# A change to a kernel

A Trainium2 kernel in raw Bass for eight cores. Each change is traced through the code before it is run; then its result is given, and at the end why.

## The inputs

From the reference program:

~~~python
kernel_name = 'mk_prb_d1_jaxref_1024_de68ec'
def setup_inputs(seed: int = 0):
    np.random.seed(seed)
    _w = jnp.asarray
    def _L0_attn_setup():
        import jax, jax.numpy as jnp
        import numpy as np
        DIM = 1024
        EPS = 1e-12
        def _rmsnorm(x, gamma):
            norm = jnp.sqrt(jnp.sum(x * x, axis=-1, keepdims=True))
            scale = jnp.asarray(np.sqrt(x.shape[-1]), x.dtype)
            return x / jnp.maximum(norm, EPS) * scale * gamma
        key = jax.random.key(seed)
        k1, k2, k3 = jax.random.split(key, 3)
        b, n, d = (2, 4096, DIM)
        x = jax.random.normal(k1, (b, n, d), dtype=jnp.float32)
        w_qkva = jax.random.normal(k2, (3 * d, d), dtype=jnp.float32) * (1.0 / np.sqrt(d))
        gamma = jnp.ones((d,), dtype=jnp.float32)
        return {'x': x, 'gamma': gamma, 'w_qkva': w_qkva}
    _L0_attn_in = _L0_attn_setup()
    def _L0_ffn_setup():
        import jax, jax.numpy as jnp
        import numpy as np
        LN_EPS = 1e-05
        def layernorm(x, g, b):
            mu = jnp.mean(x, axis=-1, keepdims=True)
            var = jnp.mean((x - mu) ** 2, axis=-1, keepdims=True)
            return (x - mu) * jax.lax.rsqrt(var + LN_EPS) * g + b
        def act_quant_fake(x):
            scale = 127.0 / jnp.clip(jnp.max(jnp.abs(x), axis=-1, keepdims=True), 1e-05)
            return jnp.clip(jnp.round(x * scale), -128.0, 127.0) / scale
        def weight_quant_fake(w):
            scale = 1.0 / jnp.clip(jnp.mean(jnp.abs(w)), 1e-05)
            return jnp.clip(jnp.round(w * scale), -1.0, 1.0) / scale
        def bitlinear(x, w, b):
            dqx = act_quant_fake(x)
            dqw = weight_quant_fake(w)
            return jnp.einsum('btd,hd->bth', dqx, dqw) + b
        key = jax.random.key(seed)
        ks = jax.random.split(key, 5)
        B, T, D, H = (8, 4096, 1024, 4096)
        return {'x': jax.random.normal(ks[0], (B, T, D), dtype=jnp.float32), 'ln1_g': jnp.ones((D,), jnp.float32), 'ln1_b': jnp.zeros((D,), jnp.float32), 'w1': jax.random.normal(ks[1], (H, D), dtype=jnp.float32) * (1.0 / np.sqrt(D)), 'b1': jax.random.normal(ks[2], (H,), dtype=jnp.float32) * 0.02, 'ln2_g': jnp.ones((H,), jnp.float32), 'ln2_b': jnp.zeros((H,), jnp.float32), 'w2': jax.random.normal(ks[3], (D, H), dtype=jnp.float32) * (1.0 / np.sqrt(H)), 'b2': jax.random.normal(ks[4], (D,), jnp.float32) * 0.02}
    _L0_ffn_in = _L0_ffn_setup()
    _d = {
        "L0_attn_x": _L0_attn_in["x"],
        "L0_attn_gamma": _L0_attn_in["gamma"],
        "L0_attn_w_qkva": _L0_attn_in["w_qkva"],
        "L0_ffn_ln1_g": _L0_ffn_in["ln1_g"],
        "L0_ffn_ln1_b": _L0_ffn_in["ln1_b"],
        "L0_ffn_w1": _L0_ffn_in["w1"],
        "L0_ffn_b1": _L0_ffn_in["b1"],
        "L0_ffn_ln2_g": _L0_ffn_in["ln2_g"],
        "L0_ffn_ln2_b": _L0_ffn_in["ln2_b"],
        "L0_ffn_w2": _L0_ffn_in["w2"],
        "L0_ffn_b2": _L0_ffn_in["b2"],
    }
    _x0 = _d["L0_attn_x"]
    _d["L0_attn_x"] = jax.random.normal(jax.random.fold_in(jax.random.key(seed), 1), (8, 4096, 1024), dtype=_x0.dtype)
    del _x0
    return _d
~~~

## The kernel

This version passes the check below.

~~~python
import ml_dtypes
import numpy as np
from contextlib import ExitStack
import concourse.bass as bass
import concourse.mybir as mybir
from concourse.mybir import AluOpType as A, ActivationFunctionType as ACT
from concourse.bass_utils import run_bass_kernel_spmd
F32 = mybir.dt.float32
BF16 = mybir.dt.bfloat16
FP16 = mybir.dt.float16
FP8 = mybir.dt.float8e4
I32 = mybir.dt.int32
AX = mybir.AxisListType.X
N_CORES = 8
SEQ = 4096
D = 1024
H = 4096
NG = 8
NTL = 32
NSLOT = 64
MAGIC = 12582912.0
HALF = 1536.0
SEED = float(0x5F3759DF - 0x80000000)
GUARD = 1e-24 / 1024.0
NWQ = 24
NBUF = 16
def job(j):
    if j < 32:
        b = j % 16
        return "sum", 0, j, b, (2 if b < 8 else 1) + j // 16 + 1, j
    t = j - 32
    if t < 64:
        if t < 8:
            r, a = t, None
        elif t < 56:
            r, a = (8 + (t - 8) // 2, None) if t % 2 else (None, (t - 8) // 2)
        else:
            r, a = None, 24 + t - 56
        if r is None:
            return "sum", 1, a, a % 8, 4 + a // 8 + 1, 32 + a
        if r < 16:
            return "round", 0, 16 + r, r, 4 if r < 8 else 3, r
        return "round", 0, r - 16, 8 + r % 8, 3 + (r - 16) // 8 + 1, r
    q = j - 96
    if q < 8:
        return "round", 1, 24 + q, q, 8, 32 + q
    m = q - 8
    return "round", 1, m, m if m < 8 else m % 4, 9 if m < 8 else 10 + (m - 8) // 4, 32 + q
def job_slot(j):
    if j < 32:
        return 7 + j * 13 // 32
    if j < 96:
        return 22 + (j - 32) * 24 // 64
    return 48 + (j - 96) * 15 // 32
SUM_SLOT = (20, 46)
TURN = 10
WQ_DVE = (0, 1, 3, 4, 6, 7, 9, 10, 12, 15, 16, 18, 21, 22)
WQ_ACT = (2, 5, 8, 11, 13, 14, 17, 19, 20, 23)
def build_program():
    nc = bass.Bass("TRN2", target_bir_lowering=False)
    x_h = nc.dram_tensor("x", [SEQ, D], F32, kind="ExternalInput").ap()
    wq_h = nc.dram_tensor("wq", [NWQ, 128, D], F32, kind="ExternalInput").ap()
    w1_h = nc.dram_tensor("w1", [32, 128, D], F32, kind="ExternalInput").ap()
    w2_h = nc.dram_tensor("w2", [32, 128, D], F32, kind="ExternalInput").ap()
    gam_h = nc.dram_tensor("gamma", [128, 8], F32, kind="ExternalInput").ap()
    b2_h = nc.dram_tensor("b2", [128, 8], F32, kind="ExternalInput").ap()
    g1_h = nc.dram_tensor("ln1g", [128, D], F32, kind="ExternalInput").ap()
    bl1_h = nc.dram_tensor("ln1b", [128, D], F32, kind="ExternalInput").ap()
    b1_h = nc.dram_tensor("b1", [4, D], F32, kind="ExternalInput").ap()
    g2_h = nc.dram_tensor("ln2g", [128, H], F32, kind="ExternalInput").ap()
    bl2_h = nc.dram_tensor("ln2b", [128, H], F32, kind="ExternalInput").ap()
    out_h = nc.dram_tensor("out", [SEQ, D], F32, kind="ExternalOutput").ap()
    at_h = nc.dram_tensor("at_scr", [D, SEQ], BF16, kind="Internal").ap()
    ident_h = nc.inline_tensor(np.eye(128, dtype=ml_dtypes.bfloat16), name="identc").ap()
    rows = lambda h, n: h[128 * n:128 * (n + 1), :]
    with ExitStack() as outer:
        SEM = lambda name: outer.enter_context(nc.semaphore(name))
        SB = lambda *aa: outer.enter_context(nc.sbuf_tensor(*aa))
        s_const = SEM("s_const")
        s_kload = SEM("s_kload")
        s_xh = [SEM(f"s_xh{r}") for r in range(4)]
        s_xl = [SEM(f"s_xl{r}") for r in range(4)]
        s_wl = [SEM(f"s_wl{b}") for b in range(NBUF)]
        s_g1l = SEM("s_g1l")
        s_xr = SEM("s_xr")
        s_tr = SEM("s_tr")
        s_xe = SEM("s_xe")
        s_mma = SEM("s_mma")
        s_mmk = SEM("s_mmk")
        s_mmq = SEM("s_mmq")
        s_sig = SEM("s_sig")
        s_scan = SEM("s_scan")
        s_mul = SEM("s_mul")
        s_atb = SEM("s_atb")
        s_ats = [SEM("s_ats0"), SEM("s_ats1")]
        s_wqd = SEM("s_wqd")
        s_wqa = SEM("s_wqa")
        s_wabs = SEM("s_wabs")
        s_wrnd = SEM("s_wrnd")
        s_wsgn = SEM("s_wsgn")
        s_wred = SEM("s_wred")
        s_mean = SEM("s_mean")
        s_msc = SEM("s_msc")
        s_l1x = SEM("s_l1x")
        s_vd = SEM("s_vd")
        s_r1 = SEM("s_r1")
        s_q1 = SEM("s_q1")
        s_xf = [SEM("s_xf0"), SEM("s_xf1")]
        s_m1 = SEM("s_m1")
        s_gel = SEM("s_gel")
        s_sq = SEM("s_sq")
        s_h1f = SEM("s_h1f")
        s_vsc = SEM("s_vsc")
        s_r2 = SEM("s_r2")
        s_q2 = SEM("s_q2")
        s_qt = [SEM(f"s_qt{c}") for c in range(4)]
        s_m2 = SEM("s_m2")
        s_of = SEM("s_of")
        s_atl = [SEM("s_atl0"), SEM("s_atl1")]
        s_xa = SEM("s_xa")
        s_mh = SEM("s_mh")
        s_last = SEM("s_last")
        s_xo = [SEM(f"s_xo{r}") for r in range(4)]
        s_acc = [SEM("s_acc0"), SEM("s_acc1")]
        s_g2l = SEM("s_g2l")
        s_bl2 = SEM("s_bl2")
        W1T = SB("w1t", [128, 8, H], FP8)
        W2F = SB("w2f", [128, 8, D], F32)
        W2T = W2F[:, :, :].bitcast(FP8).rearrange("p a (b e) -> p (a b) e", e=D)
        XB = SB("xb", [128, 4, D], F32)
        U1 = SB("u1", [128, 2, D], F32)
        QX1 = SB("qx1", [128, 2, 1152], BF16)
        XF1 = SB("xf1", [128, 2, 9, 128], BF16)
        G1 = SB("g1", [128, D], F32)
        BL1 = SB("bl1", [128, D], F32)
        B1R = SB("b1r", [128, D], BF16)
        CST = SB("cst", [128, 3], F32)
        SW = SB("sw", [128, 4], F32)
        ST_MU = SB("st_mu", [128, 32], F32)
        ST_E = SB("st_e", [128, 32], F32)
        ST_S1 = SB("st_s1", [128, 32], F32)
        ST_D1 = SB("st_d1", [128, 32], F32)
        TL = SB("tl", [128, 4], F32)
        GT = SB("gt", [128, 2, 2, 4], F32)
        TA = SB("ta", [128, 16], F32)
        ST_S2 = SB("st_s2", [128, 2], F32)
        ST_D2 = SB("st_d2", [128, 4], F32)
        def x_ready(e, n):
            if n < 4:
                e.wait_ge(s_xh[n], 16 * 9)
            else:
                e.wait_ge(s_xl[n % 4], 16 * (n // 4))
        def ln1_scales(v, n):
            r = n % 2
            x_ready(v, n)
            if n >= 2:
                v.wait_ge(s_q1, n - 1)
            else:
                v.wait_ge(s_wsgn, 46)
            v.scalar_tensor_tensor(U1[:, r, :], XB[:, n % 4, :], ST_MU[:, n:n + 1], G1[:, :],
                                   A.subtract, A.mult).then_inc(s_l1x, 1)
            v.drain()
            v.scalar_tensor_tensor(U1[:, r, :], U1[:, r, :], ST_E[:, n:n + 1], BL1[:, :], A.mult, A.add)
            v.drain()
            v.reduce_max(TL[:, 0:1], U1[:, r, :], axis=AX, apply_absolute_value=True)
            v.drain()
            v.tensor_scalar(TL[:, 1:2], TL[:, 0:1], 1e-5, 1.0 / 127.0, A.max, A.mult)
            v.drain()
            v.reciprocal(ST_S1[:, n:n + 1], TL[:, 1:2])
            v.tensor_scalar(ST_D1[:, n:n + 1], TL[:, 1:2], SW[:, 1:2], None, A.mult)
            v.drain().then_inc(s_vd, 1)
        def ln1_quant(v, n):
            r = n % 2
            if n >= 2:
                v.wait_ge(s_xf[r], 16 * (n // 2))
            else:
                v.wait_ge(s_tr, 31 + n)
            v.tensor_scalar(QX1[:, r, 1024:1152:32], ST_S1[:, n:n + 1].to_broadcast([128, 4]), SW[:, 0:1], None,
                            A.mult)
            v.wait_ge(s_r1, n + 1)
            v.tensor_scalar(QX1[:, r, 0:1024], U1[:, r, :], -MAGIC, None, A.add)
            v.drain().then_inc(s_q1, 1)
        def act_r1(sc, n):
            r = n % 2
            sc.wait_ge(s_vd, n + 1)
            sc.activation(U1[:, r, :], U1[:, r, :], ACT.Identity, bias=CST[:, 0:1],
                          scale=ST_S1[:, n:n + 1]).then_inc(s_r1, 1)
        def sp_xf(sync, n):
            r = n % 2
            sync.wait_ge(s_q1, n + 1)
            if n >= 2:
                sync.wait_ge(s_m1, 4 * (n - 1))
            sync.dma_start_transpose(XF1[:, r, :, :], QX1[:, r, :]).then_inc(s_xf[r], 16)
        with ExitStack() as stA:
            S = lambda *aa: stA.enter_context(nc.sbuf_tensor(*aa))
            WST = S("wst", [128, 4, D], F32)
            WQT = S("wqt", [128, NWQ, 8, 128], BF16)
            XRF = S("xrf", [128, 2, 8, 512], BF16)
            AF = S("af", [128, 2, 512], F32)
            KS = S("ks", [128, 2, 512], F32)
            ATB = S("atb", [128, 2, 4, 512], BF16)
            IDENT = S("ident", [128, 128], BF16)
            ONES = S("ones", [128, 128], F32)
            GAM = S("gam", [128, 8], F32)
            B2C = S("b2c", [128, 8], F32)
            STATE = S("state", [128, 8], F32)
            BNS = S("bns", [128, 12], F32)
            MV = S("mv", [128, 4, 2], F32)
            P12 = S("p12", [128, 12], F32)
            H12 = S("h12", [128, 12], F32)
            Y12 = S("y12", [128, 12], F32)
            T12 = S("t12", [128, 12], F32)
            CA = S("ca", [128, 8], F32)
            CB = S("cb", [128, 8], F32)
            WS = S("ws", [128, 64], F32)
            WRED = S("wred", [128, 2], F32)
            SCR = S("scr", [128, 1], F32)
            PS = [stA.enter_context(nc.psum_tensor(f"pa{b}", [128, 512], F32)) for b in range(6)]
            PT = stA.enter_context(nc.psum_tensor("pt", [128, 2, D], BF16))
            PM = PS[2]
            buf = ([WST[:, b, :] for b in range(4)] + [U1[:, 0, :], U1[:, 1, :], G1[:, :], BL1[:, :]]
                   + [W2F[:, b, :] for b in range(8)])
            def a_gpsimd(g):
                def wait_wq(K):
                    if K in WQ_DVE:
                        g.wait_ge(s_wqd, WQ_DVE.index(K) + 1)
                    else:
                        g.wait_ge(s_wqa, WQ_ACT.index(K) + 1)
                def load_w(h, c, b):
                    g.dma_start(buf[b], h[c, :, :]).then_inc(s_wl[b], 16)
                g.wait_ge(s_xh[1], 16)
                for c in range(NWQ):
                    if c >= 16:
                        wait_wq(c - 16)
                    load_w(wq_h, c, c % 16)
                for c in range(32):
                    b = c % 16
                    if c >= 16:
                        g.wait_ge(s_wabs, c - 16 + 1)
                    else:
                        wait_wq(16 + c if c < 8 else c)
                    load_w(w1_h, c, b)
                def load_a(a):
                    if a < 8:
                        g.wait_ge(s_wsgn, a + 1)
                    else:
                        g.wait_ge(s_wabs, 32 + a - 8 + 1)
                    load_w(w2_h, a, a % 8)
                for a in range(8):
                    load_a(a)
                for i in range(16):
                    load_a(8 + i)
                    g.wait_ge(s_wsgn, 8 + i + 1)
                    load_w(w1_h, i, 8 + i % 8)
                for a in range(24, 32):
                    load_a(a)
                for m in range(24):
                    if m < 12:
                        g.wait_ge(s_wsgn, 32 + m + 1)
                    else:
                        g.wait_ge(s_wsgn, 32 + m + 4 + 1)
                    load_w(w2_h, m, m if m < 8 else m % 4)
                    if m == 17:
                        g.wait_ge(s_mmq, NSLOT - 8)
                        g.dma_start(G2[:, :], g2_h[:, :]).then_inc(s_g2l, 16)
                    if m == 13:
                        for c in range(4):
                            g.dma_start(B1R[32 * c:32 * c + 1, :], b1_h[c:c + 1, :]).then_inc(s_g1l, 16)
                        g.dma_start(G1[:, :], g1_h[:, :]).then_inc(s_g1l, 16)
                        g.dma_start(BL1[:, :], bl1_h[:, :]).then_inc(s_g1l, 16)
            def a_sync(sync):
                def load_x(m):
                    sync.dma_start(XB[:, m % 4, :], rows(x_h, m % NTL)).then_inc(s_xh[m % 4], 16)
                for m in range(4):
                    load_x(m)
                sync.dma_start(GAM[:, :], gam_h[:, :]).then_inc(s_kload, 16)
                sync.dma_start(B2C[:, :], b2_h[:, :]).then_inc(s_kload, 16)
                sync.dma_start(IDENT[:, :], ident_h[:, :]).then_inc(s_kload, 16)
                def load_group(gr):
                    for m in range(4 * gr, 4 * gr + 4):
                        sync.wait_ge(s_xr, m - 3)
                        load_x(m)
                def at_store(f):
                    i, h = divmod(f, 2)
                    sync.wait_ge(s_atb, 4 * (f + 1))
                    sync.dma_start(
                        at_h[512 * h:512 * (h + 1), 512 * i:512 * (i + 1)].rearrange("(j p) t -> p j t", p=128),
                        ATB[:, f % 2, :, :]).then_inc(s_ats[f % 2], 16)
                load_group(1)
                for i in range(NG - 1):
                    at_store(2 * i)
                    load_group(i + 2)
                    at_store(2 * i + 1)
                at_store(2 * NG - 2)
                sp_xf(sync, 0)
                sp_xf(sync, 1)
                at_store(2 * NG - 1)
            def a_vector(v):
                v.memset(CST[:, 0:1], MAGIC)
                v.memset(CST[:, 1:2], -MAGIC)
                v.memset(CST[:, 2:3], HALF)
                v.memset(ONES[:, :], 1.0)
                v.memset(STATE[:, :], 0.0)
                v.memset(QX1[:, :, 1024:1152], 0.0)
                v.drain().then_inc(s_const, 1)
                def stats_tile(m):
                    v.wait_ge(s_xh[m % 4], 16 * (m // 4 + 1))
                    v.bn_stats(BNS[:, 0:6], XB[:, m % 4, 0:512])
                    v.bn_stats(BNS[:, 6:12], XB[:, m % 4, 512:1024])
                    v.drain()
                    v.bn_aggr(MV[:, m % 4, :], BNS[:, :])
                    v.drain()
                def stats_head(gr):
                    c0 = 4 * gr
                    mean, var = MV[:, :, 0], MV[:, :, 1]
                    v.tensor_scalar(P12[:, 0:4], var, 1e-5, None, A.add)
                    v.tensor_copy(ST_MU[:, c0:c0 + 4], mean)
                    v.drain()
                    v.reciprocal(T12[:, 0:4], P12[:, 0:4])
                    v.drain()
                    v.tensor_tensor(T12[:, 4:8], var, T12[:, 0:4], A.mult)
                    v.drain()
                    v.tensor_scalar(P12[:, 4:8], T12[:, 4:8], 1e-5, None, A.add)
                    v.tensor_scalar(P12[:, 8:12], T12[:, 4:8], GUARD, None, A.max)
                    v.drain()
                    v.tensor_scalar(H12[:, :], P12[:, :], 0.5, None, A.mult)
                    v.tensor_scalar(T12[:, :].bitcast(I32), P12[:, :].bitcast(I32), 1, None, A.logical_shift_right)
                    v.drain()
                    v.tensor_scalar(Y12[:, :].bitcast(I32), T12[:, :].bitcast(I32), -1.0, SEED, A.mult, A.add)
                    v.drain()
                def stats_tail(gr):
                    c0 = 4 * gr
                    p0 = 4 * (gr % 2)
                    mean = MV[:, :, 0]
                    for _ in range(3):
                        v.tensor_tensor(T12[:, :], Y12[:, :], Y12[:, :], A.mult)
                        v.drain()
                        v.tensor_tensor(T12[:, :], T12[:, :], H12[:, :], A.mult)
                        v.drain()
                        v.scalar_tensor_tensor(Y12[:, :], T12[:, :], 1.5, Y12[:, :], A.subtract, A.mult)
                        v.drain()
                    v.tensor_tensor(CA[:, p0:p0 + 4], Y12[:, 0:4], Y12[:, 8:12], A.mult)
                    v.tensor_tensor(ST_E[:, c0:c0 + 4], Y12[:, 0:4], Y12[:, 4:8], A.mult)
                    v.drain()
                    v.scalar_tensor_tensor(CB[:, p0:p0 + 4], mean, -1.0, CA[:, p0:p0 + 4], A.mult, A.mult)
                    v.drain()
                def norm(m):
                    gr, s = divmod(m, 4)
                    c = 4 * (gr % 2) + s
                    if m >= 2:
                        v.wait_ge(s_tr, m - 1)
                    v.tensor_scalar(QX1[:, m % 2, 0:1024], XB[:, m % 4, :], CA[:, c:c + 1], CB[:, c:c + 1],
                                    A.mult, A.add).then_inc(s_xr, 1)
                def wq_item(K):
                    b = K % 16
                    v.wait_ge(s_wl[b], 16 * (K // 16 + 1))
                    v.tensor_tensor(
                        WQT[:, K, :, :], buf[b].rearrange("p (c e) -> p c e", c=8),
                        GAM[:, :].unsqueeze(2).to_broadcast([128, 8, 128]), A.mult).then_inc(s_wqd, 1)
                def round_item(j):
                    kind, w, c, b, loads, o = job(j)
                    v.wait_ge(s_wl[b], 16 * loads)
                    v.tensor_scalar(buf[b], buf[b], SW[:, 2 * w:2 * w + 1], MAGIC, A.mult, A.add).then_inc(s_wrnd, 1)
                def mean_sum(w):
                    v.wait_ge(s_wabs, 32 * (w + 1))
                    v.reduce_sum(WRED[:, w:w + 1], WS[:, 32 * w:32 * (w + 1)], axis=AX).then_inc(s_wred, 1)
                def mean_scale(w):
                    v.wait_ge(s_mean, w + 1)
                    v.tensor_scalar(SW[:, 2 * w + 1:2 * w + 2], PM[:, w:w + 1], 1.0 / (4096.0 * 1024.0), 1e-5,
                                    A.mult, A.max).then_inc(s_msc, 1)
                    v.drain()
                    v.reciprocal(SW[:, 2 * w:2 * w + 1], SW[:, 2 * w + 1:2 * w + 2])
                    v.drain()
                for m in range(4):
                    stats_tile(m)
                stats_head(0)
                stats_tail(0)
                for m in range(4):
                    norm(m)
                v.wait_ge(s_kload, 48)
                for K in WQ_DVE[0:6]:
                    wq_item(K)
                for s in range(NSLOT):
                    i, j = divmod(s, 8)
                    m0 = 4 * (i + 1)
                    if s == 7:
                        norm(m0 + 2)
                        norm(m0 + 3)
                    if 1 <= i < NG - 1 and j == 6:
                        norm(m0 + 3)
                    for k in range(128):
                        if k < 96 and job_slot(k) == s and job(k)[0] == "round":
                            round_item(k)
                    v.wait_ge(s_sig, s + 1)
                    v.wait_ge(s_mmk, s + 1)
                    v.tensor_tensor_scan(KS[:, s % 2, :], AF[:, s % 2, :], PS[3 * (s % 2) + 1][:, :],
                                         STATE[:, j:j + 1], A.mult, A.add).then_inc(s_scan, 1)
                    v.drain()
                    v.wait_ge(s_mmq, s + 1)
                    v.tensor_tensor(AF[:, s % 2, :], PS[3 * (s % 2) + 2][:, :], KS[:, s % 2, :],
                                    A.mult).then_inc(s_mul, 1)
                    v.tensor_copy(STATE[:, j:j + 1], KS[:, s % 2, 511:512])
                    for k in range(96, 128):
                        if job_slot(k) == s:
                            round_item(k)
                    if i == 0:
                        if j <= 3:
                            for K in WQ_DVE[6:]:
                                if K // 3 == j + 3:
                                    wq_item(K)
                            stats_tile(m0 + j)
                        if j == 4:
                            stats_head(1)
                            stats_tail(1)
                            norm(m0)
                            norm(m0 + 1)
                            wq_item(21)
                            wq_item(22)
                    elif i + 1 < NG:
                        if j <= 1:
                            stats_tile(m0 + 2 * j)
                            stats_tile(m0 + 2 * j + 1)
                        if j == 2:
                            stats_head(i + 1)
                        if j == 3:
                            stats_tail(i + 1)
                            norm(m0)
                            norm(m0 + 1)
                        if j == 5:
                            norm(m0 + 2)
                    for w in range(2):
                        if s == SUM_SLOT[w]:
                            mean_sum(w)
                        if s == SUM_SLOT[w] + 1:
                            mean_scale(w)
                    if s == 60 or s == 61:
                        ln1_quant(v, s - 60)
                    if s == 58 or s == 59:
                        if s == 58:
                            v.wait_ge(s_g1l, 16 * 6)
                        ln1_scales(v, s - 58)
            def a_scalar(sc):
                sc.wait_ge(s_const, 1)
                sc.activation(SCR[:, :], CST[:, 0:1], ACT.Sigmoid)
                sc.wait_ge(s_kload, 48)
                def xr_out(m):
                    gr, s = divmod(m, 4)
                    sc.wait_ge(s_tr, m + 1)
                    sc.activation(XRF[:, gr % 2, :, 128 * s:128 * (s + 1)],
                                  PT[:, m % 2, :].rearrange("p (c e) -> p c e", c=8), ACT.Identity).then_inc(s_xe, 1)
                def atb(s):
                    j = s % 8
                    f = s // 4
                    sc.wait_ge(s_mul, s + 1)
                    if f >= 2:
                        sc.wait_ge(s_ats[f % 2], 16 * (f // 2))
                    sc.activation(ATB[:, f % 2, s % 4, :], AF[:, s % 2, :], ACT.Identity,
                                  bias=B2C[:, j:j + 1]).then_inc(s_atb, 1)
                def wq_act(K):
                    b = K % 16
                    sc.wait_ge(s_wl[b], 16 * (K // 16 + 1))
                    for c in range(8):
                        a = sc.activation(WQT[:, K, c, :], buf[b][:, 128 * c:128 * (c + 1)], ACT.Copy,
                                          scale=GAM[:, c:c + 1])
                    a.then_inc(s_wqa, 1)
                def sum_item(j):
                    kind, w, c, b, loads, o = job(j)
                    sc.wait_ge(s_wl[b], 16 * loads)
                    if o >= 2:
                        sc.wait_ge(s_wabs, o - 1)
                    sc.activation(XF1[:, o % 2, 0:8, :], buf[b].rearrange("p (c e) -> p c e", c=8), ACT.Abs, accum_out=WS[:, o:o + 1]).then_inc(s_wabs, 1)
                def sign_item(j):
                    kind, w, c, b, loads, o = job(j)
                    sc.wait_ge(s_wrnd, o + 1)
                    if w == 0:
                        dst = W1T[:, c // 4, 1024 * (c % 4):1024 * (c % 4 + 1)]
                    else:
                        dst = W2T[:, c, :]
                    sc.activation(dst, buf[b], ACT.Sign, bias=CST[:, 1:2], saturate=False).then_inc(s_wsgn, 1)
                for m in range(4):
                    xr_out(m)
                wq_act(2)
                wq_act(5)
                for s in range(NSLOT):
                    i, j = divmod(s, 8)
                    m0 = 4 * (i + 1)
                    if s == 7:
                        xr_out(m0)
                    sc.wait_ge(s_mma, s + 1)
                    if s >= 2:
                        sc.wait_ge(s_atb, s - 1)
                    sc.activation(AF[:, s % 2, :], PS[3 * (s % 2)][:, :], ACT.Sigmoid).then_inc(s_sig, 1)
                    second_turn = s == 7 or (1 <= i < NG - 1 and j == 6)
                    if second_turn:
                        xr_out(m0 + 1)
                    if s >= 1:
                        atb(s - 1)
                    if 1 <= i < NG - 1 and j == 5:
                        xr_out(m0)
                    if second_turn:
                        xr_out(m0 + 2)
                        xr_out(m0 + 3)
                    if s <= 5:
                        for K in WQ_ACT[2:]:
                            if K // 3 == s + (3 if K % 3 == 1 else 2):
                                wq_act(K)
                    for k in range(128):
                        if job(k)[0] == "sum":
                            if job_slot(k) == s:
                                sum_item(k)
                        elif job_slot(k) + (1 if k >= 96 else 0) == s:
                            sign_item(k)
                    if s == 59 or s == 60:
                        act_r1(sc, s - 59)
                sc.activation(SCR[:, :], CST[:, 0:1], ACT.Gelu)
                atb(NSLOT - 1)
            def a_tensor(t):
                t.wait_ge(s_const, 1)
                t.wait_ge(s_kload, 48)
                def xr_t(m):
                    t.wait_ge(s_xr, m + 1)
                    if m >= 2:
                        t.wait_ge(s_xe, m - 1)
                    for c in range(8):
                        tr = t.transpose(PT[:, m % 2, 128 * c:128 * (c + 1)], QX1[:, m % 2, 128 * c:128 * (c + 1)],
                                         IDENT[:, :])
                    tr.then_inc(s_tr, 1)
                for m in range(4):
                    xr_t(m)
                for s in range(NSLOT):
                    i, j = divmod(s, 8)
                    m0 = 4 * (i + 1)
                    turn = {}
                    if s == 6:
                        turn = {2: (m0,)}
                    if s == 7:
                        turn = {0: (m0 + 1,), 1: (m0 + 2, m0 + 3)}
                    if 1 <= i < NG - 1 and j == 5:
                        turn = {0: (m0,), 2: (m0 + 1,)}
                    if 1 <= i < NG - 1 and j == 6:
                        turn = {0: (m0 + 2,), 1: (m0 + 3,)}
                    for w in range(2):
                        if s == SUM_SLOT[w] + 2:
                            t.wait_ge(s_wred, w + 1)
                            t.wait_ge(s_mul, s - 1)
                            t.matmul(PM[:, w:w + 1], ONES[:, :], WRED[:, w:w + 1],
                                     start=True, stop=True).then_inc(s_mean, 1)
                    if j == 0:
                        t.wait_ge(s_xe, 4 * (i + 1))
                    for q in range(3):
                        if i == 0:
                            if 3 * j + q in WQ_DVE:
                                t.wait_ge(s_wqd, WQ_DVE.index(3 * j + q) + 1)
                            else:
                                t.wait_ge(s_wqa, WQ_ACT.index(3 * j + q) + 1)
                        if s >= 2:
                            t.wait_ge((s_sig, s_scan, s_mul)[q], s - 1)
                        for w in range(2):
                            if s == SUM_SLOT[w] + 2 and q == 2:
                                t.wait_ge(s_msc, w + 1)
                        for c in range(8):
                            mm = t.matmul(PS[3 * (s % 2) + q][:, :], WQT[:, 3 * j + q, c, :],
                                          XRF[:, i % 2, c, :], start=(c == 0), stop=(c == 7))
                        mm.then_inc((s_mma, s_mmk, s_mmq)[q], 1)
                        for m in turn.get(q, ()):
                            xr_t(m)
        with ExitStack() as stB:
            S = lambda *aa: stB.enter_context(nc.sbuf_tensor(*aa))
            QX2F = S("qx2f", [128, 2, 32, 128], BF16)
            H1 = S("h1", [128, 2, H], BF16)
            U2 = S("u2", [128, H], F32)
            QX2O = S("qx2o", [128, H], FP16)
            QX2 = S("qx2", [128, H], BF16)
            G2 = S("g2", [128, H], BF16)
            BL2 = S("bl2", [128, H], BF16)
            SQJ = S("sqj", [128, 2, D], BF16)
            ATL = S("atl", [128, 2, D], BF16)
            OUTF = S("outf", [128, 2, D], F32)
            PP = [stB.enter_context(nc.psum_tensor(f"pp{b}", [128, 1024], F32)) for b in range(3)]
            P2 = stB.enter_context(nc.psum_tensor("p2", [128, 1024], F32))
            def b_gpsimd(g):
                def store_x(n):
                    x_ready(g, n)
                    g.dma_start(rows(out_h, n), XB[:, n % 4, :]).then_inc(s_xo[n % 4], 16)
                def next_x(n):
                    g.wait_ge(s_l1x, n - 3)
                    g.wait_ge(s_xo[n % 4], 16 * (n // 4))
                    g.dma_start(XB[:, n % 4, :], rows(x_h, n)).then_inc(s_xl[n % 4], 16)
                def accumulate(n):
                    g.wait_ge(s_of, n + 1)
                    g.wait_ge(s_xo[n % 4], 16 * (n // 4 + 1))
                    g.dma_start(rows(out_h, n), OUTF[:, n % 2, :], accum_op=A.add).then_inc(s_acc[n % 2], 16)
                g.wait_ge(s_mmq, NSLOT)
                g.dma_start(BL2[:, :], bl2_h[:, :]).then_inc(s_bl2, 16)
                g.wait_ge(s_gel, 4)
                for n in range(4):
                    store_x(n)
                for n in (4, 5):
                    next_x(n)
                for n in (4, 5):
                    store_x(n)
                for n in range(NTL + 1):
                    if n + 6 < NTL:
                        next_x(n + 6)
                    if n >= 2:
                        accumulate(n - 2)
                    if n + 6 < NTL - 1:
                        store_x(n + 6)
                for r in range(2):
                    g.wait_ge(s_acc[r], 16 * (16 - r))
            def b_sync(sync):
                def load_at(n):
                    if n >= 2:
                        sync.wait_ge(s_of, n - 1)
                    sync.dma_start_transpose(ATL[:, n % 2, :], at_h[:, 128 * n:128 * (n + 1)]).then_inc(s_atl[n % 2], 16)
                def sp_qx2(n):
                    for c in range(4):
                        sync.wait_ge(s_q2, 4 * n + c + 1)
                        if n >= 2:
                            sync.wait_ge(s_m2, n - 1)
                        sync.dma_start_transpose(
                            QX2F[:, n % 2, 8 * c:8 * (c + 1), :],
                            QX2[:, 1024 * c:1024 * (c + 1)]).then_inc(s_qt[c], 16)
                sp_xf(sync, 2)
                for r in range(2):
                    sync.wait_ge(s_ats[r], 16 * NG)
                load_at(0)
                load_at(1)
                sync.wait_ge(s_wsgn, 64)
                for n in range(NTL):
                    sp_qx2(n)
                    if n + 3 < NTL:
                        sp_xf(sync, n + 3)
                    if 1 <= n < NTL - 1:
                        load_at(n + 1)
                sync.wait_ge(s_of, NTL)
                sync.dma_start(rows(out_h, NTL - 1)[:, 0:512], XB[:, 3, 0:512]).then_inc(s_last, 16)
                for r in range(2):
                    sync.wait_ge(s_acc[r], 16 * (16 - r))
                sync.wait_ge(s_last, 32)
            def b_vector(v):
                def ln2(n):
                    r = n % 2
                    v.wait_ge(s_sq, 4 * (n + 1))
                    v.tensor_reduce(TA[:, 0:2], GT[:, r, :, :], axis=AX, op=A.add)
                    v.drain()
                    v.tensor_scalar(TA[:, 2:4], TA[:, 0:2], 1.0 / 4096.0, None, A.mult)
                    v.drain()
                    v.scalar_tensor_tensor(TA[:, 4:5], TA[:, 2:3], TA[:, 2:3], TA[:, 3:4], A.mult, A.subtract)
                    if n == 0:
                        v.wait_ge(s_g2l, 16)
                        v.wait_ge(s_mmq, NSLOT)
                    parts = 4 if n > TURN else 1
                    for c in range(parts):
                        e = slice(H // parts * c, H // parts * (c + 1))
                        if n >= 1:
                            v.wait_ge(s_r2, 4 * (n - 1) + 4 // parts * (c + 1))
                        p = v.scalar_tensor_tensor(U2[:, e], H1[:, r, e], TA[:, 2:3], G2[:, e], A.subtract, A.mult)
                    p.then_inc(s_h1f, 1)
                    if n > TURN:
                        for c in range(4):
                            quant2(n - 1, c)
                    v.drain()
                    if n >= 1 and n + 2 < NTL:
                        ln1_quant(v, n + 2)
                    v.tensor_scalar(TA[:, 5:6], TA[:, 4:5], -1.0, 0.0, A.mult, A.max)
                    v.drain()
                    v.tensor_scalar(TA[:, 6:7], TA[:, 5:6], 1e-5, None, A.add)
                    v.tensor_scalar(TA[:, 7:8], TA[:, 5:6], 0.5, 0.5e-5, A.mult, A.add)
                    v.drain()
                    v.tensor_scalar(TA[:, 8:9].bitcast(I32), TA[:, 6:7].bitcast(I32), 1, None, A.logical_shift_right)
                    v.drain()
                    v.tensor_scalar(TA[:, 9:10].bitcast(I32), TA[:, 8:9].bitcast(I32), -1.0, SEED, A.mult, A.add)
                    for _ in range(3):
                        v.drain()
                        v.scalar_tensor_tensor(TA[:, 10:11], TA[:, 9:10], TA[:, 7:8], TA[:, 9:10], A.mult, A.mult)
                        v.drain()
                        v.scalar_tensor_tensor(TA[:, 9:10], TA[:, 10:11], 1.5, TA[:, 9:10], A.subtract, A.mult)
                    v.drain()
                    if n == 0:
                        v.wait_ge(s_bl2, 16)
                    v.scalar_tensor_tensor(U2[:, :], U2[:, :], TA[:, 9:10], BL2[:, :], A.mult, A.add)
                    v.drain()
                    if n > TURN:
                        finish(n - 2)
                    v.reduce_max(TA[:, 11:12], U2[:, :], axis=AX, apply_absolute_value=True)
                    v.drain()
                    v.tensor_scalar(TA[:, 12:13], TA[:, 11:12], 1e-5, 1.0 / 127.0, A.max, A.mult)
                    v.drain()
                    v.reciprocal(ST_S2[:, r:r + 1], TA[:, 12:13])
                    v.tensor_scalar(ST_D2[:, n % 4:n % 4 + 1], TA[:, 12:13], SW[:, 3:4], None, A.mult)
                    v.drain().then_inc(s_vsc, 1)
                def quant2(n, c):
                    v.wait_ge(s_r2, 4 * n + c + 1)
                    if n >= 1:
                        v.wait_ge(s_qt[c], 16 * n)
                    v.tensor_scalar(QX2[:, 1024 * c:1024 * (c + 1)], QX2O[:, 1024 * c:1024 * (c + 1)],
                                    -HALF, None, A.add).then_inc(s_q2, 1)
                def finish(n):
                    r = n % 2
                    v.wait_ge(s_m2, n + 1)
                    v.wait_ge(s_atl[r], 16 * (n // 2 + 1))
                    if n >= 2:
                        v.wait_ge(s_acc[r], 16 * (n // 2))
                    if n == 0:
                        for h in range(2):
                            v.wait_ge(s_ats[h], 16 * NG)
                    P = PP[0] if n == NTL - 2 else P2
                    v.scalar_tensor_tensor(OUTF[:, r, :], P[:, :], ST_D2[:, n % 4:n % 4 + 1], ATL[:, r, :],
                                           A.mult, A.add).then_inc(s_of, 1)
                def finish_last():
                    n = NTL - 1
                    x_ready(v, n)
                    v.wait_ge(s_atl[1], 16 * 16)
                    v.tensor_tensor(XB[:, 3, :], XB[:, 3, :], ATL[:, 1, :], A.add).then_inc(s_xa, 1)
                    v.drain()
                    for h in range(2):
                        if h == 0:
                            v.wait_ge(s_mh, 1)
                        else:
                            v.wait_ge(s_m2, NTL)
                        c = slice(512 * h, 512 * (h + 1))
                        v.scalar_tensor_tensor(XB[:, 3, c], PP[1][:, c], ST_D2[:, n % 4:n % 4 + 1], XB[:, 3, c],
                                               A.mult, A.add).then_inc(s_of, 1)
                ln1_scales(v, 2)
                ln1_quant(v, 2)
                for n in range(NTL):
                    ln2(n)
                    if 1 <= n < TURN:
                        finish(n - 1)
                    if n == 0:
                        for c in range(4):
                            quant2(n, c)
                    if n + 3 < NTL:
                        ln1_scales(v, n + 3)
                    if 1 <= n < TURN:
                        for c in range(4):
                            quant2(n, c)
                for c in range(4):
                    quant2(NTL - 1, c)
                finish(NTL - 2)
                finish_last()
            def b_scalar(sc):
                def gelu(n, c):
                    r = n % 2
                    g = 4 * n + c
                    sc.wait_ge(s_m1, g + 1)
                    if n >= 2:
                        sc.wait_ge(s_h1f, n - 1)
                    sc.activation(H1[:, r, 1024 * c:1024 * (c + 1)], PP[g % 3][:, :], ACT.Gelu,
                                  scale=ST_D1[:, n:n + 1], accum_out=GT[:, r, 0, c:c + 1]).then_inc(s_gel, 1)
                def square(n, c):
                    r = n % 2
                    o = 4 * n + c
                    sc.wait_ge(s_gel, o + 1)
                    if o >= 2:
                        sc.wait_ge(s_sq, o - 1)
                    sc.activation(SQJ[:, o % 2, :], H1[:, r, 1024 * c:1024 * (c + 1)], ACT.Square,
                                  accum_out=GT[:, r, 1, c:c + 1]).then_inc(s_sq, 1)
                def round2(n, c):
                    r = n % 2
                    sc.wait_ge(s_vsc, n + 1)
                    if n >= 1:
                        sc.wait_ge(s_q2, 4 * n)
                    sc.activation(QX2O[:, 1024 * c:1024 * (c + 1)], U2[:, 1024 * c:1024 * (c + 1)], ACT.Identity,
                                  bias=CST[:, 2:3], scale=ST_S2[:, r:r + 1]).then_inc(s_r2, 1)
                sc.wait_ge(s_mmq, NSLOT)
                sc.wait_ge(s_atb, NSLOT)
                for n in range(NTL):
                    gelu(n, 0)
                    square(n, 0)
                    gelu(n, 1)
                    square(n, 1)
                    if n == 0:
                        act_r1(sc, 2)
                    if 2 <= n <= TURN:
                        act_r1(sc, n + 1)
                    gelu(n, 2)
                    square(n, 2)
                    gelu(n, 3)
                    square(n, 3)
                    if n >= 1:
                        for c in range(4):
                            round2(n - 1, c)
                        if TURN <= n < NTL - 2:
                            act_r1(sc, n + 2)
                for c in range(4):
                    round2(NTL - 1, c)
                sc.wait_ge(s_of, NTL + 1)
                sc.dma_start(rows(out_h, NTL - 1)[:, 512:1024], XB[:, 3, 512:1024]).then_inc(s_last, 16)
            def b_tensor(t):
                def first(n):
                    r = n % 2
                    t.wait_ge(s_xf[r], 16 * (n // 2 + 1))
                    for c in range(4):
                        g = 4 * n + c
                        o = [PP[(g + h // 2) % 3][:, 512 * (h % 2):512 * (h % 2 + 1)] for h in range(4)]
                        if c % 2 == 0:
                            if g == 0:
                                t.wait_ge(s_wsgn, 32)
                                t.wait_ge(s_g1l, 16 * 6)
                                t.wait_ge(s_sig, NSLOT)
                                t.wait_ge(s_scan, NSLOT - 1)
                                t.wait_ge(s_mul, NSLOT - 1)
                            if g == 2:
                                t.wait_ge(s_scan, NSLOT)
                                t.wait_ge(s_mul, NSLOT)
                            if g >= 2:
                                t.wait_ge(s_gel, g - 1)
                            for h in range(4):
                                q = 512 * (c // 2)
                                t.matmul(o[h], XF1[32 * h:32 * h + 1, r, 8, :], B1R[32 * h:32 * h + 1, q:q + 512],
                                         start=True, stop=False)
                        for h in range(2):
                            for k in range(8):
                                mm = t.matmul(o[h], XF1[:, r, k, :],
                                              W1T[:, k, 1024 * c + 512 * h:1024 * c + 512 * (h + 1)],
                                              start=False, stop=(k == 7))
                        mm.then_inc(s_m1, 1)
                def second(n):
                    r = n % 2
                    P = PP[0] if n == NTL - 2 else P2
                    if n == NTL - 2:
                        t.wait_ge(s_gel, 4 * NTL)
                    elif 1 <= n < NTL - 1:
                        t.wait_ge(s_of, n)
                    elif n == 0:
                        t.wait_ge(s_wsgn, 64)
                    if n == NTL - 1:
                        for h in range(2):
                            for c in range(4):
                                if h == 0:
                                    t.wait_ge(s_qt[c], 16 * (n + 1))
                                for k in range(8 * c, 8 * (c + 1)):
                                    mm = t.matmul(PP[1][:, 512 * h:512 * (h + 1)], QX2F[:, r, k, :],
                                                  W2T[:, k, 512 * h:512 * (h + 1)],
                                                  start=(k == 0), stop=(k == 31))
                            mm.then_inc((s_mh, s_m2)[h], 1)
                        return
                    for c in range(4):
                        t.wait_ge(s_qt[c], 16 * (n + 1))
                        for k in range(8 * c, 8 * (c + 1)):
                            for h in range(2):
                                mm = t.matmul(P[:, 512 * h:512 * (h + 1)], QX2F[:, r, k, :],
                                              W2T[:, k, 512 * h:512 * (h + 1)],
                                              start=(k == 0), stop=(k == 31))
                    mm.then_inc(s_m2, 1)
                first(0)
                first(1)
                for n in range(NTL):
                    if n + 2 < NTL:
                        first(n + 2)
                    second(n)
        blk = outer.enter_context(nc.Block())
        @blk.gpsimd
        def _(g):
            a_gpsimd(g)
            b_gpsimd(g)
        @blk.sync
        def _(sync):
            a_sync(sync)
            b_sync(sync)
        @blk.vector
        def _(v):
            a_vector(v)
            b_vector(v)
        @blk.scalar
        def _(sc):
            a_scalar(sc)
            b_scalar(sc)
        @blk.tensor
        def _(t):
            a_tensor(t)
            b_tensor(t)
    return nc
_CACHE = {}
def kernel(L0_attn_x, L0_attn_gamma, L0_attn_w_qkva, L0_ffn_ln1_g, L0_ffn_ln1_b,
           L0_ffn_w1, L0_ffn_b1, L0_ffn_ln2_g, L0_ffn_ln2_b, L0_ffn_w2, L0_ffn_b2):
    if "nc" not in _CACHE:
        _CACHE["nc"] = build_program()
    nc = _CACHE["nc"]
    f = lambda a: np.asarray(a, dtype=np.float32)
    lay = lambda a: np.ascontiguousarray(a)
    rep = lambda a: lay(np.broadcast_to(f(a).reshape(1, -1), (128, f(a).size)))
    x = f(L0_attn_x)
    wq = f(L0_attn_w_qkva).reshape(3, 8, 128, 8, 128)[::-1]
    base = {
        "wq": lay(wq.transpose(1, 0, 4, 3, 2)).reshape(NWQ, 128, D),
        "w1": lay(f(L0_ffn_w1).reshape(4, 1024, 8, 128).transpose(2, 0, 3, 1)).reshape(32, 128, D),
        "w2": lay(f(L0_ffn_w2).reshape(1024, 32, 128).transpose(1, 2, 0)),
        "gamma": lay(f(L0_attn_gamma).reshape(8, 128).T),
        "b2": lay(f(L0_ffn_b2).reshape(8, 128).T),
        "ln1g": rep(L0_ffn_ln1_g),
        "ln1b": rep(L0_ffn_ln1_b),
        "b1": lay(f(L0_ffn_b1).reshape(2, 4, 512).transpose(1, 0, 2)).reshape(4, D),
        "ln2g": rep(L0_ffn_ln2_g),
        "ln2b": rep(L0_ffn_ln2_b),
    }
    in_maps = [dict(base, x=lay(x[c])) for c in range(N_CORES)]
    res = run_bass_kernel_spmd(nc, in_maps, core_ids=list(range(N_CORES)))
    return np.stack([np.asarray(res.results[c]["out"]) for c in range(N_CORES)], axis=0)
~~~

## The check

Each version is built for the chip and then run in the instruction-level simulator with its race detector on. The run must end, and the outputs must be finite and agree with the reference within bounds. A version can fail by a data race, a semaphore race, a deadlock, NaN or inf, wrong values, a read of memory that it has not written, or a refusal by the build. The simulator fills memory that was never written with NaN and refuses most reads of bytes that still belong to an earlier tile.

## Change 1, to the kernel above

~~~diff
--- before.py
+++ after.py
@@ -150,7 +150,7 @@
                 e.wait_ge(s_xh[n], 16 * 9)
             else:
                 e.wait_ge(s_xl[n % 4], 16 * (n // 4))
-        def ln1_scales(v, n):
+        def ln1_affine(v, n):
             r = n % 2
             x_ready(v, n)
             if n >= 2:
@@ -162,6 +162,8 @@
             v.drain()
             v.scalar_tensor_tensor(U1[:, r, :], U1[:, r, :], ST_E[:, n:n + 1], BL1[:, :], A.mult, A.add)
             v.drain()
+        def ln1_absmax(v, n):
+            r = n % 2
             v.reduce_max(TL[:, 0:1], U1[:, r, :], axis=AX, apply_absolute_value=True)
             v.drain()
             v.tensor_scalar(TL[:, 1:2], TL[:, 0:1], 1e-5, 1.0 / 127.0, A.max, A.mult)
@@ -169,6 +171,9 @@
             v.reciprocal(ST_S1[:, n:n + 1], TL[:, 1:2])
             v.tensor_scalar(ST_D1[:, n:n + 1], TL[:, 1:2], SW[:, 1:2], None, A.mult)
             v.drain().then_inc(s_vd, 1)
+        def ln1_scales(v, n):
+            ln1_affine(v, n)
+            ln1_absmax(v, n)
         def ln1_quant(v, n):
             r = n % 2
             if n >= 2:
@@ -400,6 +405,9 @@
                     v.tensor_tensor(AF[:, s % 2, :], PS[3 * (s % 2) + 2][:, :], KS[:, s % 2, :],
                                     A.mult).then_inc(s_mul, 1)
                     v.tensor_copy(STATE[:, j:j + 1], KS[:, s % 2, 511:512])
+                    if s == 57:
+                        v.wait_ge(s_g1l, 16 * 6)
+                        ln1_scales(v, 0)
                     for k in range(96, 128):
                         if job_slot(k) == s:
                             round_item(k)
@@ -435,10 +443,10 @@
                             mean_scale(w)
                     if s == 60 or s == 61:
                         ln1_quant(v, s - 60)
-                    if s == 58 or s == 59:
-                        if s == 58:
-                            v.wait_ge(s_g1l, 16 * 6)
-                        ln1_scales(v, s - 58)
+                    if s == 58:
+                        ln1_affine(v, 1)
+                    if s == 59:
+                        ln1_absmax(v, 1)
             def a_scalar(sc):
                 sc.wait_ge(s_const, 1)
                 sc.activation(SCR[:, :], CST[:, 0:1], ACT.Sigmoid)
@@ -510,8 +518,8 @@
                                 sum_item(k)
                         elif job_slot(k) + (1 if k >= 96 else 0) == s:
                             sign_item(k)
-                    if s == 59 or s == 60:
-                        act_r1(sc, s - 59)
+                    if s == 58 or s == 60:
+                        act_r1(sc, (s - 58) // 2)
                 sc.activation(SCR[:, :], CST[:, 0:1], ACT.Gelu)
                 atb(NSLOT - 1)
             def a_tensor(t):
@@ -588,6 +596,9 @@
                     g.dma_start(XB[:, n % 4, :], rows(x_h, n)).then_inc(s_xl[n % 4], 16)
                 def accumulate(n):
                     g.wait_ge(s_of, n + 1)
+                    if n == NTL - 2:
+                        for c in range(4):
+                            g.wait_ge(s_qt[c], 16 * NTL)
                     g.wait_ge(s_xo[n % 4], 16 * (n // 4 + 1))
                     g.dma_start(rows(out_h, n), OUTF[:, n % 2, :], accum_op=A.add).then_inc(s_acc[n % 2], 16)
                 g.wait_ge(s_mmq, NSLOT)
@@ -614,7 +625,7 @@
                         sync.wait_ge(s_of, n - 1)
                     sync.dma_start_transpose(ATL[:, n % 2, :], at_h[:, 128 * n:128 * (n + 1)]).then_inc(s_atl[n % 2], 16)
                 def sp_qx2(n):
-                    for c in range(4):
+                    for c in (0, 2) if n == NTL - 1 else range(4):
                         sync.wait_ge(s_q2, 4 * n + c + 1)
                         if n >= 2:
                             sync.wait_ge(s_m2, n - 1)
@@ -784,8 +795,16 @@
                             round2(n - 1, c)
                         if TURN <= n < NTL - 2:
                             act_r1(sc, n + 2)
+                def qx2_last(c):
+                    sc.wait_ge(s_q2, 4 * (NTL - 1) + c + 1)
+                    sc.wait_ge(s_m2, NTL - 2)
+                    sc.dma_start_transpose(
+                        QX2F[:, (NTL - 1) % 2, 8 * c:8 * (c + 1), :],
+                        QX2[:, 1024 * c:1024 * (c + 1)]).then_inc(s_qt[c], 16)
                 for c in range(4):
                     round2(NTL - 1, c)
+                qx2_last(1)
+                qx2_last(3)
                 sc.wait_ge(s_of, NTL + 1)
                 sc.dma_start(rows(out_h, NTL - 1)[:, 512:1024], XB[:, 3, 512:1024]).then_inc(s_last, 16)
             def b_tensor(t):
~~~

### Trace

1. The hunks, in order.
 - `ln1_scales` is split into `ln1_affine` (U1, XB, G1, BL1, `s_l1x`) and `ln1_absmax` (TL, ST_S1, ST_D1, `s_vd`), with a wrapper calling both.
 - In `a_vector`, tile 0 runs at slot 57 before the round items, with the `s_g1l` wait. Tile 1's affine runs at the end of slot 58 and its absmax at the end of slot 59.
 - In `a_scalar`, `act_r1(0)` moves from slot 59 to 58; `act_r1(1)` stays at 60.
 - `accumulate(30)` on gpsimd first waits for `s_qt[0..3]` at 512.
 - `sp_qx2(31)` issues only c = 0 and 2 on sync.
 - `b_scalar` issues c = 1 and 3 by `qx2_last` after `round2(31, c)`.

2. The split itself. The affine half ends with `v.drain()` after writing `U1[:, r, :]`, and the absmax half begins with `reduce_max` on the same bytes. For n ≥ 2 the wrapper produces the former instruction order. In the absmax half `r` is redefined, so each name is bound.

3. Are G1 and BL1 present at slot 57? Gpsimd sends four B1R rows, G1 and BL1, six times 16 = 96, after the load for m = 13. That load waits for `s_wsgn` at 32+13+4+1 = 50, meaning the sign with o = 49, q = 17, k = 113. Its round slot is 48 + 17*15//32 = 55, and its sign is in scalar's slot 56. Vector has passed slot 55 before slot 57. Of vector's work, scalar's slot 56 waits only for `s_mul` for slot 55 and earlier rounds. The wait at slot 57 therefore depends on nothing vector issues later.

4. Are those buffers free of weights? G1 and BL1 are `buf[6]` and `buf[7]`, U1 is `buf[4]` and `buf[5]`. Their last jobs are m = 4 to 7, o = 44 to 47. The affine half waits for `s_wsgn` at 46, which covers U1; the G1 and BL1 loads sit behind 50, which covers 48. From m = 8 the buffers are `m % 4`, so the round items of slots 57 to 59 touch WST only. U1[1], written in slot 58, survives to slot 59.

5. Is XB tile 0 reloaded in time? `x_ready` asks `s_xh[0]` for 144, nine loads. The ninth is m = 32 in `load_group(8)`, after `at_store(12)` (`s_atb` 52) and `s_xr` 29. norm(28) is the 29th, at i = 6, j = 3, slot 51. m = 33 needs norm(29), also in slot 51. Neither needs vector past slot 57. ST_MU and ST_E for tiles 0 and 1 date from the first group; SW[:, 1] from slot 21.

6. The scalar side in slots 58 to 61. `s_vd` becomes 1 in vector's slot 57 and 2 in slot 59. Scalar waits for 1 at the end of slot 58. Vector's slot 57 tail needs no later scalar work: its round items need a load gated on the sign four jobs earlier. Rounds per slot number two or three, so that sign is at the latest in scalar's same-numbered slot; scalar executes signs before `act_r1`. Slot 60 waits for `s_vd` 2; vector's slot 59 needs `s_sig` 60 and signs through scalar slot 59, all earlier. `ln1_quant(0)` at slot 60 needs `s_r1` 1 (scalar slot 58), and `ln1_quant(1)` at slot 61 needs 2 (scalar slot 60). No cycle appears.

7. TL is shared by the two tiles. Tile 0's readers finish before the `v.drain()` carrying `s_vd`, and tile 1 writes TL in slot 59. In slot 57 the new call follows the STATE copy, whose bytes slot 65 would next read; no such slot exists. `act_r1(0)` rewrites U1[0] after `s_vd` 1, following the last vector read, and `ln1_quant` reads it after `s_r1`.

8. Scalar's transposes: order of data. `qx2_last(1)` waits for `s_q2` at 126 and `qx2_last(3)` at 128. QX2 chunk c is written by the instruction carrying that increment, so it has landed. The target is slot 1 of QX2F; its last reader is second(29), and `s_m2` at 30 covers it. The printed wait `NTL - 2` equals the former n - 1. The operands match sync's in shape and dtype, and the Trainium skill, on the DMA page, allows plain transposes from ACT as well as SP.

9. Can two queues confuse `s_qt[1]`? Sync adds 31 times, to 496; scalar adds the last 16. `quant2(31, 1)` waits for `s_qt[1]` at 496 before the `s_q2` increment scalar waits for. The last increment therefore starts after all others landed. Tensor's waits for 496 and 512 have unique meanings.

10. Does the gpsimd wait lock anything? `s_qt` at 512 needs `quant2(31)`, then the transposes. `quant2(31)` needs `s_r2` 125 to 128 and `s_qt` 496; `round2(31)` needs `s_vsc` 32 and `s_q2` 124. None needs accumulate(30). `finish(30)` needs `s_acc[0]` at 240, which is accumulates 0 to 28. Scalar's later wait for `s_of` 33 comes after both transposes are issued, so tensor gets all four chunks. The final `s_acc[0]` of 256 follows accumulate(30).

11. Do two transpose streams overlap? Sync issues c = 0 at `s_q2` 125, and scalar issues c = 1 at 126 without waiting for `s_qt[0]`. c = 2 and c = 3 are likewise unordered. The Trainium skill, on the DMA page, says transposes from SP and ACT in flight together can silently corrupt both destinations on the chip, with full semaphore counts. That hazard is real for hardware. Here the destinations are disjoint (k ranges 0 to 7, 8 to 15, 16 to 23, 24 to 31), the sources are disjoint, and no byte is accessed by both. The check is an instruction-level simulation with detection of memory and semaphore races; nothing printed says that it models crossbar interleaving. This stays open as a risk of wrong values or a refusal.

12. Weighing. The moved phase-one accesses are covered by `s_g1l`, `s_wsgn`, `s_xh`, `s_vd` and `s_r1` together with vector's drains, and the waits form no cycle. The riskiest new access is scalar's transpose into QX2F slot 1; `sc.wait_ge(s_m2, NTL - 2)` and the `s_q2` wait close it as a memory access. The overlap of transpose streams is the one remaining danger, more a chip matter than one of ordering bytes. The forecast is a pass, with doubt from step 11.

Verdict before the run: it passes the check (chance of passing: 66 in 100).

### Result

The version failed with a data race.

~~~text
RaceCondition: Serialization hazard (transpose DMA then transpose DMA): the earlier instruction completes at semaphore $160 >= 512 and engine Activation has only waited for $160 >= 496 when the current instruction issues; two descriptor streams (different issuing engines or SWDGE queues) may have crossbar transposes in flight at the same time. On trn2 both complete with status ok while whole source rows can land in the wrong columns of both destinations. Make that engine wait for the value the earlier instruction completes at, its full completion count: a smaller count, or waiting only until the earlier instruction has issued, is not enough.
Earlier instruction:
I-1173 :  SP DmaTransposeAnt out=[dt.bfloat16@qx2f_set+4096:[[8192, 128], [128, 8], [1, 128]]] in=[dt.bfloat16@qx2_set:[[4096, 128], [1, 1024]]] tile_src_rows=16 tile_src_cols=128  update:S[s_qt0]+=16
Current instruction:
I-6891 : ACT DmaTransposeAnt out=[dt.bfloat16@qx2f_set+5120:[[8192, 128], [128, 8], [1, 128]]] in=[dt.bfloat16@qx2_set+1024:[[4096, 128], [1, 1024]]] tile_src_rows=16 tile_src_cols=128  update:S[s_qt1]+=16
~~~

## Trying a fix

Step 11 found this: SP's c = 0 completes at `s_qt[0]` ($160) 512, but `qx2_last(1)` issues with 496 known. Scalar must await every SP transpose: c = 2 at 512, tile 30's c = 1, 3 at 496, and `load_at(30)`, `load_at(31)` at `s_atl` 256. SP issues none afterwards.

~~~diff
--- before.py
+++ after.py
@@ -804,4 +804,8 @@
                 for c in range(4):
                     round2(NTL - 1, c)
+                for c in range(4):
+                    sc.wait_ge(s_qt[c], 16 * (NTL - c % 2))
+                for r in range(2):
+                    sc.wait_ge(s_atl[r], 16 * 16)
                 qx2_last(1)
                 qx2_last(3)
~~~

All SP transposes then precede both scalar ones: the XF1 transposes are covered through `s_m1`, the others by full counts. SP's last two need only `round2(31)`, already issued, and `load_at(31)` needs `s_of` 30, independent of scalar's transposes, so no cycle appears. Each `s_atl` gains exactly 16 loads. The remaining risk is a hidden fault after this point, such as the detector's view of `s_qt[1]` and `s_qt[3]` being incremented from two engines. Chance of passing: 87 in 100.

The patched version passed the check.

The run confirms that the check accepts the order with these waits; the patched version was not run on a chip. The patch cures the fault. `s_qt[1]` at 496 was already implied by `quant2(31, 1)`; the other added waits were not tested alone. Chunk 1 now follows chunk 2, so no overlap between the queues remains. "need only `round2(31)`" is false: SP also waits for `s_m2` at 30, `quant2(31)` for `s_qt` at 496.

## Why change 1 failed

The deciding rule stands in the message and in the Trainium skill, on the DMA page: when two streams both transpose, the later stream's first transpose waits for the earlier stream's full completion count. The transposes from SP and those from ACT are two streams, whatever bytes they touch.

Before the change, `sp_qx2` ran `range(4)` for every tile and all printed DMA transposes came from SP, one stream, so the rule asked for no wait. A chip would be exposed: the page reports silent corruption of both destinations, measured on trn2. Corruption in this kernel itself was not run.

The trace in hindsight. Step 11 found the exact pair and stated the skill's corruption rule, then left it "open as a risk". It weighed "no byte is accessed by both", but the page states the condition by stream, SP against ACT, and disjoint destinations are no exemption. Step 12 then set the hazard aside as "more a chip matter" and forecast a pass.

Step 8 cited the same page for the legality of ACT transposes, yet passed over its warning on two streams. No step listed SP's other transposes that can still be in flight at `qx2_last(1)`: tile 30's chunks 2 and 3 and `load_at(31)`. The patched version waits for those too.

Step 6 argued its round gates by rate, and counted they hold: slot 57 rounds q = 20 and 21, whose loads are gated on the signs of q = 16 and 17, both in scalar's slot 56. Step 3's recount holds: job 113 is in slot 55, its sign in slot 56.

To carry over. When a change issues some DMA transposes from a second engine (SP and ACT), check that its first transpose waits for the full completion count of every transpose the other engine may still have in flight, even where sources and destinations are disjoint. If the first engine transposes again afterwards, its next transpose must be ordered after the second engine's in the same way.
